# A change to a kernel

A Trainium2 kernel in raw Bass. Each change is traced through the code before it is run; then its result is given, and at the end why.

## The inputs

From the reference program:

~~~python
kernel_name = 'mk_adj_resnorm_d2_adj_r2_4f6245'
~~~

The reference program's inputs, by name, type and shape:

~~~text
x: float32 [16, 512, 256]
adj: int32 [16, 512, 512]
L0_gnn_W1: float32 [256, 512]
L0_gnn_att_src1: float32 [4, 128]
L0_gnn_att_dst1: float32 [4, 128]
L0_gnn_b1: float32 [512]
L0_gnn_W2: float32 [512, 256]
L0_gnn_att_src2: float32 [1, 256]
L0_gnn_att_dst2: float32 [1, 256]
L0_gnn_b2: float32 [256]
L1_gnn_W: float32 [256, 256]
L1_gnn_a: float32 [512, 1]
~~~

## The kernel

This version passes the check below. Parts that the changes do not touch are left out, as marked.

~~~python
from contextlib import ExitStack
import concourse.bass as bass
from concourse import mybir
P = 128
F32 = mybir.dt.float32
BF16 = mybir.dt.bfloat16
I32 = mybir.dt.int32
ALU = mybir.AluOpType
ACT = mybir.ActivationFunctionType
MASKED = -9.0e15
SLOPE = 0.2
EPS = 1e-5
LOWEST = -3.0e38
class Unit:
    def __init__(self, kind, index, per_batch, batch, parity, half):
        self.kind = kind
        self.index = index
        self.batch = batch
        self.parity = parity
        self.half = half
        self.per_batch = per_batch
        self.flow = "x" if kind == "h" else kind
    def count(self, per_unit, done):
        return self.batch * (self.per_batch * per_unit) + (self.index * per_unit + done)
def gat_kernel(nc, x, adj, W1, as1, ad1, b1, W2, as2, ad2, b2, W3, a3, out):
    B, N, D = x.shape
    HF = W1.shape[1]
    H, F = as1.shape
    NB = N // P
    KD = D // P
    KH = HF // P
    DO = W2.shape[1]
    DX = DO + 2
    FOLDS = 2 * KD * H + 2 * KH + 2 * KD + 2
    assert F == P and N == 512 and KH == H and DO == D and W3.shape[1] == DO
    with ExitStack() as ctx:
# ... lines 37 to 42 left out
        ident = sb("ident", [P, P])
# ... lines 44 to 46 left out
        w1 = sb("w1", [P, KD, HF])
        w2 = sb("w2", [P, KH, DX])
        w3 = sb("w3", [P, KD, DX])
        src1 = sb("src1", [P, KD, 97])
        dst1 = sb("dst1", [P, KD, H])
# ... lines 52 to 55 left out
        x_in = sb("x_in", [P, 2, NB, D])
# ... lines 57 to 59 left out
        val1 = sb("val1", [P, 2, NB, HF])
        col1 = sb("col1", [P, 2, NB, H])
        adj_in = sb("adj_in", [P, NB, N], I32)
        mask_n = sb("mask_n", [P, NB, N], BF16)
        x_t = sb("x_t", [P, KD, N])
        rows1 = sb("rows1", [97, N])
        row1 = sb("row1", [P, H, N])
        low1 = sb("low1", [P, H, N])
        h_t = sb("h_t", [P, KH, N])
        val2 = sb("val2", [P, NB, DX])
        val3 = sb("val3", [P, NB, DX])
        cols2 = sb("cols2", [P, NB])
        cols3 = sb("cols3", [P, NB])
        rows2 = sb("rows2", [1, N])
        rows3 = sb("rows3", [1, N])
        row2 = sb("row2", [P, N])
        row3 = sb("row3", [P, N])
        low2 = sb("low2", [P, N])
        low3 = sb("low3", [P, N])
        xb2 = sb("xb2", [P, NB, D])
        res1 = sb("res1", [P, NB, D])
        x1 = sb("x1", [P, NB, D])
        x1_t = sb("x1_t", [P, KD, N])
        act3 = sb("act3", [P, NB, D])
# ... lines 84 to 89 left out
        score = sb("score", [P, 2, NB, N])
        prob = sb("prob", [P, NB, N])
        top = sb("top", [P, 2, NB])
        zsum = sb("zsum", [P, 2, NB])
        zinv = sb("zinv", [P, 2, NB])
# ... lines 95 to 97 left out
        bT = [bank("bT0"), bank("bT1")]
        bU = [bank("bU0"), bank("bU1")]
        bG = [bank("bG0"), bank("bG1")]
        bR = bank("bR")
        bS = bank("bS")
# ... lines 103 to 112 left out
        x_loaded = [sem("x_loaded0"), sem("x_loaded1")]
        out_stored = sem("out_stored")
        mask_made = sem("mask_made")
        masks_turned = sem("masks_turned")
        masks_out = sem("masks_out")
        diag_saved = sem("diag_saved")
        mask_ready = sem("mask_ready")
        xt_turned = sem("xt_turned")
        xt_ready = sem("xt_ready")
        rows1_done = sem("rows1_done")
        cols1_done = sem("cols1_done")
        rows1_ready = sem("rows1_ready")
        row1_ready = sem("row1_ready")
        low1_ready = sem("low1_ready")
        col1_ready = sem("col1_ready")
        val1_done = sem("val1_done")
        val1_ready = sem("val1_ready")
        val2_done = sem("val2_done")
        val2_ready = sem("val2_ready")
        rows2_done = sem("rows2_done")
        rows2_ready = sem("rows2_ready")
        row2_ready = sem("row2_ready")
        low2_ready = sem("low2_ready")
        cols2_ready = sem("cols2_ready")
        val3_done = sem("val3_done")
        val3_ready = sem("val3_ready")
        rows3_done = sem("rows3_done")
        rows3_ready = sem("rows3_ready")
        row3_ready = sem("row3_ready")
        low3_ready = sem("low3_ready")
        cols3_ready = sem("cols3_ready")
        x1t_turned = sem("x1t_turned")
        x1t_ready = sem("x1t_ready")
        mask_copied = sem("mask_copied")
        diag_back = sem("diag_back")
        flows = ("x", "L2", "L3")
        leaky_ready = {f: sem(f"leaky_ready_{f}") for f in flows}
        y_ready = {f: sem(f"y_ready_{f}") for f in flows}
        e_ready = {f: sem(f"e_ready_{f}") for f in flows}
        zinv_ready = {f: sem(f"zinv_ready_{f}") for f in flows}
        scaled = {f: sem(f"scaled_{f}") for f in ("x", "L3")}
        turned = {f: sem(f"turned_{f}") for f in ("x", "L2")}
        prob_ready = {f: sem(f"prob_ready_{f}") for f in ("x", "L2")}
        att_done = {f: sem(f"att_done_{f}") for f in flows}
# ... lines 157 to 159 left out
        h_ready = sem("h_ready")
        xb2_ready = sem("xb2_ready")
        res1_ready = sem("res1_ready")
        stats1 = sem("stats1")
        moments1 = sem("moments1")
        var1 = sem("var1")
        rstd1 = sem("rstd1")
        x1_ready = sem("x1_ready")
        act3_ready = sem("act3_ready")
        leaky3_ready = sem("leaky3_ready")
        res2_ready = sem("res2_ready")
        stats2 = sem("stats2")
        moments2 = sem("moments2")
        var2 = sem("var2")
        rstd2 = sem("rstd2")
        y_out_ready = sem("y_out_ready")
# ... lines 176 to 189 stand in the diff
                body(n, n % 2, n)
            with engine.Fori(1, 1 + pairs) as pair:
                body(pair * 2 + 1, 1, None)
                body(pair * 2 + 2, 0, None)
            for n in range(3 + 2 * pairs, B + 2):
                body(n, n % 2, n)
        class At:
            def __init__(self, n_at):
                inside = n_at is None
                self.heads = inside or n_at < B
                self.tail = inside or 1 <= n_at <= B
# ... lines 201 to 208 stand in the diff
        def _(sp):
            def load(n, p, at_start):
                if not at_start:
                    sp.wait_ge(mask_made, n * NB)
                sp.dma_start(adj_in[:], adj[n].rearrange("(b p) s -> p b s", p=P)).then_inc(adj_loaded, 16)
            def load_x(n, p, waits):
                if waits:
                    sp.wait_ge(xb2_ready, n - 1)
                sp.dma_start(x_in[:, p], x[n].rearrange("(b p) f -> p b f", p=P)).then_inc(x_loaded[p], 16)
# ... lines 218 to 222 left out
            sp.dma_start(w2[:, :, 0:DO], W2.rearrange("(k p) n -> p k n", p=P)).then_inc(weights_in, 16)
            sp.dma_start(att2s, as2.to_broadcast([P, DO])).then_inc(weights_in, 16)
            sp.dma_start(att2d, ad2.to_broadcast([P, DO])).then_inc(weights_in, 16)
            sp.dma_start(w3[:, :, 0:DO], W3.rearrange("(k p) n -> p k n", p=P)).then_inc(weights_in, 16)
            sp.dma_start(att3, a3.rearrange("(o a) c -> o (a c)", o=1).to_broadcast([P, 2 * DO])).then_inc(weights_in, 16)
            sp.dma_start(bias2[:], b2.rearrange("(o a) -> o a", o=1).to_broadcast([P, DO])).then_inc(weights_in, 16)
            with nc.allow_non_contiguous_dma(reason="512 words, once"):
                sp.dma_start(bias1[:], b1.rearrange("(h p) -> p h", p=P)).then_inc(weights_in, 16)
            def body(n, p, n_at):
# ... lines 232 to 238 stand in the diff
            steps(sp, body)
            sp.wait_ge(out_stored, 16 * B)
        @block.gpsimd
        def _(pool):
            nc.gpsimd.memset(ident[:], 0.0).then_inc(const0, 1)
            nc.gpsimd.memset(off_diag[:], 1.0).then_inc(const0, 1)
            nc.gpsimd.memset(neg_half[:], -0.5).then_inc(consts, 1)
            nc.gpsimd.memset(src1[:], 0.0).then_inc(consts, 1)
# ... lines 247 to 253 left out
            def make_mask(n, at_start):
# ... lines 255 to 257 left out
                settle(pool)
                for b in range(NB):
                    nc.gpsimd.tensor_scalar(mask_n[:, b], adj_in[:, b], 0, MASKED, ALU.is_le, ALU.mult).then_inc(mask_made, 1)
            def fix_diag(n, p):
                blocks = mask_t[p][:].rearrange("p (b c) -> p b c", c=N + P)[:, :, 0:P]
                pool.wait_ge(masks_out, (n + 1) * 2)
                settle(pool)
                nc.gpsimd.tensor_copy(diag[:, p], blocks).then_inc(diag_saved, 1)
# ... lines 266 to 283 stand in the diff
                nc.gpsimd.tensor_scalar(var_eps[:, which], moments[:, which, :, 1], EPS, 1.0, ALU.add, ALU.mult).then_inc(var_sem, 1)
                pool.wait_ge(var_sem, m + 1)
# ... lines 286 to 309 stand in the diff
                        pool.wait_ge(res1_ready, (n - 1) * NB)
# ... lines 311 to 320 stand in the diff
                    nc.gpsimd.tensor_copy(mask3[:, 0:NB * N], mask_t[q][:, 0:NB * N]).then_inc(mask_copied, 1)
                    pool.wait_ge(mask_copied, n)
# ... lines 323 to 351 stand in the diff
                            dd = 2 * g + d
# ... lines 353 to 386 stand in the diff
                        pe.wait_ge(evacuated, m * NB + b - 1)
                    else:
                        pe.wait_ge(before[0], before[1] + b)
                    for k in range(K):
                        if b == 0:
                            pe.wait_ge(ready, m * K + k + 1)
                        ins = nc.tensor.matmul(bG[b % 2][:, 0:DX], values_t[:, k, b * P:(b + 1) * P], weight[:, k],
                                               start=(k == 0), stop=(k == K - 1))
                    ins.then_inc(done, 1)
                pe.wait_ge(rows_free[0], rows_free[1])
                for b in range(NB):
                    pe.wait_ge(evacuated, m * NB + b + 1)
                    ins = nc.tensor.transpose(bR[0:1, b * P:(b + 1) * P], values[:, b, DO:DO + 1], ident[:])
                ins.then_inc(rows_done, 1)
            def turn(u, free):
                for s in range(NB):
# ... lines 403 to 407 left out
                    for d in range(NB):
# ... lines 409 to 413 left out
                        ins = nc.tensor.transpose(bT[s % 2][:, d * P:(d + 1) * P],
                                                  score[:, u.half, d, s * P:(s + 1) * P], ident[:])
                    ins.then_inc(turned[u.flow], 1)
            def attend_head(u):
                to = bU[u.index % 2]
                for s in range(NB):
                    pe.wait_ge(prob_ready["x"], u.count(NB, s + 1))
                    ins = nc.tensor.matmul(to[:], val1[:, u.parity, s, u.index * P:(u.index + 1) * P], prob[:, s],
                                           start=(s == 0), stop=(s == NB - 1))
                ins.then_inc(att_done["x"], 1)
            def attend_tail(u, left, right):
                for g in range(2):
                    for d in range(2 * g, 2 * g + 2):
                        for s in range(NB):
                            ins = nc.tensor.matmul(bU[g][:, (d % 2) * DO:(d % 2 + 1) * DO],
                                                   left[:, s, d * P:(d + 1) * P], right[:, s, 0:DO],
                                                   start=(s == 0), stop=(s == NB - 1))
# ... lines 431 to 511 stand in the diff
                                     scale=-1.0).then_inc(elu_r_ready, 1)
                act.wait_ge(elu_r_ready, u.count(1, 1))
                if not (isinstance(u.batch, int) and u.batch == 0 and u.index == 0):
                    act.wait_ge(h_ready, u.count(1, 0))
                nc.scalar.activation(elu_e[:], elu_r[:], ACT.Exp, scale=-1.0).then_inc(elu_e_ready, 1)
            def prepare_masks(n, p):
                for g in range(2):
                    act.wait_ge(masks_turned, n * 2 + g + 1)
                    nc.scalar.copy(mask_t[p][:, 2 * g * N:2 * (g + 1) * N], bG[g][:].bitcast(BF16)).then_inc(masks_out, 1)
            def prepare_x(n):
                for k in range(KD):
                    act.wait_ge(xt_turned, n * KD + k + 1)
                    nc.scalar.copy(x_t[:, k], bG[k][:]).then_inc(xt_ready, 1)
            def prepare_rows(n, first):
                act.wait_ge(rows1_done, n + 1)
                if not first:
                    act.wait_ge(row1_ready, n * H)
                nc.scalar.copy(rows1[:], bR[0:97, :]).then_inc(rows1_ready, 1)
            def values_out(m, done, values, ready):
# ... lines 531 to 554 stand in the diff
                    values_out(n - 1, val2_done, val2, val2_ready)
                    act.wait_ge(rows2_done, n)
                    if at.old:
# ... lines 558 to 588 stand in the diff
            dve.wait_ge(weights_in, 160)
            dve.wait_ge(consts, 5)
            def fold(w, a, to):
                nc.vector.tensor_tensor_reduce(junk[:, 0:w.shape[-1]], w, a, 1.0, 0.0, ALU.mult, ALU.add, to).then_inc(folded, 1)
# ... lines 593 to 595 left out
            for k in range(KD):
# ... lines 597 to 600 left out
            for k in range(KH):
                fold(w2[:, k, 0:DO], att2s, w2[:, k, DO:DO + 1])
                fold(w2[:, k, 0:DO], att2d, w2[:, k, DO + 1:DO + 2])
            for k in range(KD):
                fold(w3[:, k, 0:DO], att3[:, 0:DO], w3[:, k, DO:DO + 1])
                fold(w3[:, k, 0:DO], att3[:, DO:2 * DO], w3[:, k, DO + 1:DO + 2])
            nc.vector.tensor_scalar(bias1_neg[:], bias1[:], -1.0, None, ALU.mult).then_inc(folded, 1)
            nc.vector.tensor_scalar(bias1_one[:], bias1[:], 1.0, None, ALU.add).then_inc(folded, 1)
            def col1_out(n, p):
# ... lines 610 to 619 stand in the diff
                        .then_inc(leaky_ready[u.flow], 1)
                def add_mask(b):
                    mask = (mask3 if u.kind == "L3" else mask_t[u.parity])[:, b * N:(b + 1) * N]
                    dve.wait_ge(leaky_ready[u.flow], u.count(NB, b + 1))
                    settle(dve)
                    nc.vector.tensor_tensor_reduce(score[:, u.half, b], mask, score[:, u.half, b], -1.0, -LOWEST,
                                                   ALU.add, ALU.min, top[:, u.half, b:b + 1]).then_inc(y_ready[u.flow], 1)
                leaky(0)
                for b in range(1, NB):
                    leaky(b)
                    add_mask(b - 1)
                add_mask(NB - 1)
            def invert(u):
                dve.wait_ge(e_ready[u.flow], u.count(NB, NB))
                nc.vector.reciprocal(zinv[:, u.half], zsum[:, u.half]).then_inc(zinv_ready[u.flow], 1)
                dve.wait_ge(zinv_ready[u.flow], u.count(1, 1))
            def scale_head(u):
                invert(u)
                for b in range(NB):
                    nc.vector.tensor_scalar(score[:, u.half, b], score[:, u.half, b], zinv[:, u.half, b:b + 1], None,
                                            ALU.mult).then_inc(scaled["x"], 1)
            def elu_out(u):
                k = u.index
                dve.wait_ge(elu_e_ready, u.count(1, 1))
                nc.vector.scalar_tensor_tensor(elu_p[:], bU[k % 2][:], bias1_one[:, k:k + 1], elu_e[:], ALU.add, ALU.max)\
                    .then_inc(elu_p_ready, 1)
                dve.wait_ge(elu_p_ready, u.count(1, 1))
                nc.vector.tensor_scalar(h_t[:, k], elu_p[:], -1.0, None, ALU.add).then_inc(h_ready, 1)
            def norm_stats(m, which, res, stats_sem, moments_sem):
                for b in range(NB):
                    nc.vector.bn_stats(stats[:, which, b], res[:, b]).then_inc(stats_sem, 1)
                for b in range(NB):
                    dve.wait_ge(stats_sem, m * NB + b + 1)
                    settle(dve)
                    nc.vector.bn_aggr(moments[:, which, b], stats[:, which, b]).then_inc(moments_sem, 1)
            def norm_out(m, which, res, rstd_sem, to, done):
                dve.wait_ge(rstd_sem, m + 1)
                for b in range(NB):
# ... lines 658 to 677 stand in the diff
                        cut = act3[:, 2 * g:2 * g + 2].rearrange("p b f -> p (b f)")
                        nc.vector.tensor_tensor(cut, bU[g][:], cut, ALU.max).then_inc(leaky3_ready, 1)
                    dve.wait_ge(leaky3_ready, (n - 1) * 2)
                    nc.vector.tensor_tensor(res2[:].rearrange("p b f -> p (b f)"), act3[:].rearrange("p b f -> p (b f)"),
# ... lines 682 to 717 stand in the diff
                        dve.wait_ge(att_done["L2"], (n - 1) * 2 + b // 2 + 1)
                        nc.vector.scalar_tensor_tensor(res1[:, b], bU[b // 2][:, (b % 2) * DO:(b % 2 + 1) * DO],
                                                       zinv[:, l2.half, b:b + 1], xb2[:, b], ALU.mult, ALU.add)\
                            .then_inc(res1_ready, 1)
# ... lines 722 to 760 stand in the diff
def kernel(**inputs):
    import numpy as _np
    import concourse.bacc as _bacc
# ... lines 764 to 776 left out
~~~

## The check

Each version is built for the chip and then run in the instruction-level simulator with its race detector on. The run must end, and the outputs must be finite and agree with the reference within bounds. A version can fail by a data race, a semaphore race, a deadlock, NaN or inf, wrong values, a read of memory that it has not written, or a refusal by the build. The simulator fills memory that was never written with NaN and refuses most reads of bytes that still belong to an earlier tile.

## Change 1, to the kernel above

~~~diff
--- before.py
+++ after.py
@@ -176,14 +176,9 @@
         def settle(engine):
             engine.nop(nofuse=True)
         def plan(n, p):
-            h = [Unit("h", k, H, n, p, (0, 1, 1, 0)[k]) for k in range(H)]
-            l2 = Unit("L2", 0, 1, n - 1, 1 - p, 0)
-            l3 = Unit("L3", 0, 1, n - 1, 1 - p, 1)
-            l3_before = Unit("L3", 0, 1, n - 2, p, 1)
-            return [(h[0], l3_before), (h[1], h[0]), (l2, h[1]), (h[2], l2), (h[3], h[2]), (l3, h[3])]
-        def runs(u, n_at):
-            lag = {"h": 0, "L2": 1, "L3": 1}[u.kind]
-            return n_at is None or 0 <= n_at - lag < B
+            h = [Unit("h", k, H, n, p, (0, 0, 0, 1)[k]) for k in range(H)]
+            h3_before = Unit("h", H - 1, H, n - 1, 1 - p, 1)
+            return h3_before, h, Unit("L2", 0, 1, n - 1, 1 - p, 1), Unit("L3", 0, 1, n - 2, p, 1)
         def steps(engine, body):
             pairs = (B - 4) // 2
             for n in range(0, 3):
@@ -201,8 +196,6 @@
                 self.old = inside or 2 <= n_at
                 self.older = inside or 3 <= n_at
                 self.prepare = inside or n_at + 1 < B
-                self.first = n_at == 0
-                self.second = n_at == 1
                 self.num = n_at
         block = ctx.enter_context(nc.Block())
         @block.sync
@@ -232,7 +225,7 @@
                 at = At(n_at)
                 if at.prepare:
                     load(n + 1, 1 - p, False)
-                    load_x(n + 1, 1 - p, not at.first)
+                    load_x(n + 1, 1 - p, at.tail)
                 if at.old:
                     sp.wait_ge(y_out_ready, (n - 1) * NB)
                     sp.dma_start(out[n - 2].rearrange("(b p) f -> p b f", p=P), y_out[:]).then_inc(out_stored, 16)
@@ -266,18 +259,28 @@
                 pool.wait_ge(diag_saved, n + 1)
                 for b in range(NB):
                     nc.gpsimd.tensor_tensor(blocks[:, b], blocks[:, b], off_diag[:], ALU.mult).then_inc(mask_ready, 1)
-            def spread_rows(n, at_start):
-                pool.wait_ge(rows1_ready, n + 1)
                 pool.wait_ge(mask_ready, (n + 1) * NB)
-                for h in range(H):
-                    if not at_start:
-                        pool.wait_ge(y_ready["x"], ((n - 1) * H + h + 1) * NB)
-                    settle(pool)
-                    nc.gpsimd.partition_broadcast(row1[:, h], rows1[32 * h:32 * h + 1, :], P).then_inc(row1_ready, 1)
-                    pool.wait_ge(row1_ready, n * H + h + 1)
-                    settle(pool)
-                    nc.gpsimd.tensor_scalar(low1[:, h], row1[:, h], SLOPE, 1.0, ALU.mult, ALU.mult).then_inc(low1_ready, 1)
-                    pool.wait_ge(low1_ready, n * H + h + 1)
+            def spread_row(n, h, at_start):
+                if h == 0:
+                    pool.wait_ge(rows1_ready, n + 1)
+                if not at_start:
+                    pool.wait_ge(y_ready["x"], ((n - 1) * H + h + 1) * NB)
+                settle(pool)
+                nc.gpsimd.partition_broadcast(row1[:, h], rows1[32 * h:32 * h + 1, :], P).then_inc(row1_ready, 1)
+                pool.wait_ge(row1_ready, n * H + h + 1)
+                settle(pool)
+                nc.gpsimd.tensor_scalar(low1[:, h], row1[:, h], SLOPE, 1.0, ALU.mult, ALU.mult).then_inc(low1_ready, 1)
+                pool.wait_ge(low1_ready, n * H + h + 1)
+            def spread_tail(m, rows_ready, rows, row, row_sem, low, low_sem, kind, waits):
+                pool.wait_ge(rows_ready, m + 1)
+                if waits:
+                    pool.wait_ge(y_ready[kind], m * NB)
+                settle(pool)
+                nc.gpsimd.partition_broadcast(row[:], rows[:], P).then_inc(row_sem, 1)
+                pool.wait_ge(row_sem, m + 1)
+                settle(pool)
+                nc.gpsimd.tensor_scalar(low[:], row[:], SLOPE, 1.0, ALU.mult, ALU.mult).then_inc(low_sem, 1)
+                pool.wait_ge(low_sem, m + 1)
             def norm_scale(m, which, moments_sem, var_sem, rstd_sem, dve_done, waits):
                 pool.wait_ge(moments_sem, (m + 1) * NB)
                 settle(pool)
@@ -286,24 +289,15 @@
                 if waits:
                     pool.wait_ge(dve_done, m * NB)
                 nc.gpsimd.tensor_tensor(rstd[:, which], var_eps[:, which], neg_half[:], ALU.pow).then_inc(rstd_sem, 1)
+                pool.wait_ge(rstd_sem, m + 1)
             make_mask(0, True)
+            for h in range(H):
+                spread_row(0, h, True)
             fix_diag(0, 0)
-            spread_rows(0, True)
             def body(n, p, n_at):
                 at = At(n_at)
                 q = 1 - p
-                if at.old:
-                    norm_scale(n - 2, 1, moments2, var2, rstd2, y_out_ready, at.older)
-                if at.tail:
-                    pool.wait_ge(rows2_ready, n)
-                    if at.old:
-                        pool.wait_ge(y_ready["L2"], (n - 1) * NB)
-                        pool.wait_ge(rstd2, n - 1)
-                    settle(pool)
-                    nc.gpsimd.partition_broadcast(row2[:], rows2[:], P).then_inc(row2_ready, 1)
-                    pool.wait_ge(row2_ready, n)
-                    settle(pool)
-                    nc.gpsimd.tensor_scalar(low2[:], row2[:], SLOPE, 1.0, ALU.mult, ALU.mult).then_inc(low2_ready, 1)
+                if at.tail:
                     pool.wait_ge(x_loaded[q], (n - (1 + q)) * 8 + 16)
                     pool.wait_ge(weights_in, 160)
                     if at.old:
@@ -311,10 +305,14 @@
                     for b in range(NB):
                         ins = nc.gpsimd.tensor_tensor(xb2[:, b], x_in[:, q, b], bias2[:], ALU.add)
                     ins.then_inc(xb2_ready, 1)
+                    pool.wait_ge(xb2_ready, n)
+                if at.old:
+                    spread_tail(n - 2, rows3_ready, rows3, row3, row3_ready, low3, low3_ready, "L3", at.older)
+                if at.tail:
+                    spread_tail(n - 1, rows2_ready, rows2, row2, row2_ready, low2, low2_ready, "L2", at.old)
                 if at.prepare:
                     make_mask(n + 1, False)
                 if at.tail:
-                    norm_scale(n - 1, 0, moments1, var1, rstd1, x1_ready, at.old)
                     if at.old:
                         pool.wait_ge(y_ready["L3"], (n - 1) * NB)
                     settle(pool)
@@ -323,29 +321,56 @@
                     settle(pool)
                     nc.gpsimd.tensor_copy(mask3[:].rearrange("p (b c) -> p b c", c=N + P)[:, :, 0:P],
                                           diag[:, q]).then_inc(diag_back, 1)
-                    pool.wait_ge(y_ready["L2"], n * NB)
-                    pool.wait_ge(rows3_ready, n)
                     pool.wait_ge(diag_back, n)
-                    if at.old:
-                        pool.wait_ge(y_ready["L3"], (n - 1) * NB)
-                    settle(pool)
-                    nc.gpsimd.partition_broadcast(row3[:], rows3[:], P).then_inc(row3_ready, 1)
-                    pool.wait_ge(row3_ready, n)
-                    settle(pool)
-                    nc.gpsimd.tensor_scalar(low3[:], row3[:], SLOPE, 1.0, ALU.mult, ALU.mult).then_inc(low3_ready, 1)
-                if at.prepare:
+                if at.old:
+                    norm_scale(n - 2, 1, moments2, var2, rstd2, y_out_ready, at.older)
+                if at.prepare:
+                    pool.wait_ge(mask_made, (n + 2) * NB)
+                    spread_row(n + 1, 0, False)
+                    spread_row(n + 1, 1, False)
                     fix_diag(n + 1, q)
-                    spread_rows(n + 1, False)
+                    spread_row(n + 1, 2, False)
+                if at.tail:
+                    norm_scale(n - 1, 0, moments1, var1, rstd1, x1_ready, at.old)
+                if at.prepare:
+                    spread_row(n + 1, 3, False)
             steps(pool, body)
         @block.tensor
         def _(pe):
-            def prepare(n, p, first, tail):
+            def turn_x(n, p, before):
+                pe.wait_ge(x_loaded[p], (n - p) * 8 + 16)
+                for k in range(KD):
+                    if before:
+                        pe.wait_ge(before[0], before[1] + k)
+                    for b in range(NB):
+                        ins = nc.tensor.transpose(bG[k][:, b * P:(b + 1) * P], x_in[:, p, b, k * P:(k + 1) * P], ident[:])
+                    ins.then_inc(xt_turned, 1)
+            def scores_1(n, before):
+                pe.wait_ge(xt_ready, (n + 1) * KD)
+                if before:
+                    pe.wait_ge(before[0], before[1])
+                for k in range(KD):
+                    ins = nc.tensor.matmul(bR[0:97, :], src1[:, k], x_t[:, k], start=(k == 0), stop=(k == KD - 1))
+                ins.then_inc(rows1_done, 1)
+                if before:
+                    pe.wait_ge(col1_ready, n)
+                for b in range(NB):
+                    for k in range(KD):
+                        ins = nc.tensor.matmul(bS[:, b * H:(b + 1) * H], x_t[:, k, b * P:(b + 1) * P], dst1[:, k],
+                                               start=(k == 0), stop=(k == KD - 1))
+                ins.then_inc(cols1_done, 1)
+            def values_1(n, blocks):
+                for b in blocks:
+                    if b >= 2:
+                        pe.wait_ge(masks_out, n * 2 + b - 1)
+                    for k in range(KD):
+                        ins = nc.tensor.matmul(bG[b % 2][:], x_t[:, k, b * P:(b + 1) * P], w1[:, k],
+                                               start=(k == 0), stop=(k == KD - 1))
+                    ins.then_inc(val1_done, 1)
+            def turn_masks(n):
                 pe.wait_ge(mask_made, (n + 1) * NB)
                 for g in range(2):
-                    if tail:
-                        pe.wait_ge(val3_ready, (n - 1) * NB - 1 + g)
-                    elif not first:
-                        pe.wait_ge(val1_ready, n * NB - 1 + g)
+                    pe.wait_ge(val1_ready, n * NB + g + 1)
                     to = bG[g][:].bitcast(BF16)
                     for d in range(2):
                         for s in range(NB):
@@ -353,34 +378,6 @@
                             ins = nc.tensor.transpose(to[:, d * N + s * P:d * N + (s + 1) * P],
                                                       mask_n[:, s, dd * P:(dd + 1) * P], ident_b[:])
                     ins.then_inc(masks_turned, 1)
-                pe.wait_ge(x_loaded[p], (n - p) * 8 + 16)
-                for k in range(KD):
-                    pe.wait_ge(masks_out, n * 2 + k + 1)
-                    for b in range(NB):
-                        ins = nc.tensor.transpose(bG[k][:, b * P:(b + 1) * P], x_in[:, p, b, k * P:(k + 1) * P], ident[:])
-                    ins.then_inc(xt_turned, 1)
-                pe.wait_ge(xt_ready, (n + 1) * KD)
-                if tail:
-                    pe.wait_ge(rows3_ready, n - 1)
-                elif not first:
-                    pe.wait_ge(rows1_ready, n)
-                for k in range(KD):
-                    ins = nc.tensor.matmul(bR[0:97, :], src1[:, k], x_t[:, k], start=(k == 0), stop=(k == KD - 1))
-                ins.then_inc(rows1_done, 1)
-                if not first:
-                    pe.wait_ge(col1_ready, n)
-                for b in range(NB):
-                    for k in range(KD):
-                        ins = nc.tensor.matmul(bS[:, b * H:(b + 1) * H], x_t[:, k, b * P:(b + 1) * P], dst1[:, k],
-                                               start=(k == 0), stop=(k == KD - 1))
-                ins.then_inc(cols1_done, 1)
-                for b in range(NB):
-                    if b >= 2:
-                        pe.wait_ge(val1_ready, n * NB + b - 1)
-                    for k in range(KD):
-                        ins = nc.tensor.matmul(bG[b % 2][:], x_t[:, k, b * P:(b + 1) * P], w1[:, k],
-                                               start=(k == 0), stop=(k == KD - 1))
-                    ins.then_inc(val1_done, 1)
             def project(m, values_t, ready, weight, K, done, evacuated, before, rows_done, rows_free, values):
                 for b in range(NB):
                     if b >= 2:
@@ -431,81 +428,106 @@
                     ins.then_inc(att_done[u.flow], 1)
             pe.wait_ge(consts, 5)
             pe.wait_ge(folded, FOLDS)
-            prepare(0, 0, True, False)
+            turn_x(0, 0, None)
+            scores_1(0, None)
+            values_1(0, (0, 1))
+            turn_masks(0)
+            values_1(0, (2, 3))
             def body(n, p, n_at):
                 at = At(n_at)
                 q = 1 - p
-                units = plan(n, p)
-                h = [units[0][0], units[1][0], units[3][0], units[4][0]]
-                l2, l3, l3_before = units[2][0], units[5][0], units[0][1]
-                if at.old:
-                    pe.wait_ge(scaled["L3"], l3_before.count(NB, NB))
+                h3_before, h, l2, l3 = plan(n, p)
+                if at.old:
+                    for k in range(KD):
+                        if at.heads:
+                            pe.wait_ge(val1_ready, (n + 1) * NB - 1 + k)
+                        else:
+                            pe.wait_ge(val2_ready, (n - 1) * NB - 1 + k)
+                        for b in range(NB):
+                            if k == 0:
+                                pe.wait_ge(x1_ready, (n - 2) * NB + b + 1)
+                            ins = nc.tensor.transpose(bG[k][:, b * P:(b + 1) * P], x1[:, b, k * P:(k + 1) * P], ident[:])
+                        ins.then_inc(x1t_turned, 1)
+                if at.tail:
+                    turn(h3_before, (prob_ready["x"], h3_before.count(NB, 0) - 1))
+                if at.old:
+                    project(n - 2, x1_t, x1t_ready, w3, KD, val3_done, val3_ready, (x1t_ready, (n - 2) * KD + 1),
+                            rows3_done, (rows1_ready, n + 1) if at.heads else (rows2_ready, n - 1), val3)
+                if at.tail:
+                    if at.old:
+                        pe.wait_ge(res1_ready, (n - 1) * NB)
+                    else:
+                        pe.wait_ge(h_ready, (n - 1) * H + 2)
+                    attend_head(h3_before)
+                if at.heads:
+                    turn(h[0], (prob_ready["x"], h[0].count(NB, 0) - 1) if at.tail else None)
+                if at.tail:
+                    project(n - 1, h_t, h_ready, w2, KH, val2_done, val2_ready,
+                            (val3_ready, (n - 1) * NB - 1) if at.old else (val1_ready, (n + 1) * NB - 1),
+                            rows2_done, (rows3_ready, n - 1) if at.old else (rows1_ready, n + 1), val2)
+                if at.heads:
                     if at.tail:
+                        pe.wait_ge(h_ready, (n - 1) * H + 3)
+                    pe.wait_ge(val1_ready, (n + 1) * NB)
+                    attend_head(h[0])
+                if at.prepare:
+                    turn_x(n + 1, q, (val2_ready, n * NB - 1) if at.tail else (val1_ready, (n + 1) * NB - 1))
+                if at.old:
+                    pe.wait_ge(scaled["L3"], l3.count(NB, NB))
+                    if at.heads:
+                        pe.wait_ge(h_ready, n * H + 1)
+                    elif at.tail:
                         pe.wait_ge(h_ready, n * H)
                     else:
                         pe.wait_ge(res1_ready, (n - 1) * NB)
-                    attend_tail(l3_before, score[:, l3_before.half], val3)
-                if at.tail:
-                    before = (val1_ready, (n + 1) * NB - 1) if at.heads else (val3_ready, (n - 1) * NB - 1)
-                    rows_free = (rows1_ready, n + 1) if at.heads else (rows3_ready, n - 1)
-                    project(n - 1, h_t, h_ready, w2, KH, val2_done, val2_ready, before, rows2_done, rows_free, val2)
-                if at.heads:
-                    turn(h[0], None if at.first else (prob_ready["x"], h[0].batch * (H * NB) - 1))
-                    pe.wait_ge(val1_ready, (n + 1) * NB)
+                    attend_tail(l3, score[:, l3.half], val3)
+                if at.prepare:
+                    scores_1(n + 1, (rows2_ready, n) if at.tail else (rows1_ready, n + 1))
+                if at.heads:
+                    turn(h[1], (prob_ready["x"], h[1].count(NB, 0) - 1))
+                if at.prepare:
+                    values_1(n + 1, (0, 1))
+                if at.heads:
                     if at.old:
                         pe.wait_ge(leaky3_ready, (n - 1) * 2)
-                    elif at.second:
+                    elif at.tail:
                         pe.wait_ge(h_ready, n * H)
-                    attend_head(h[0])
-                    turn(h[1], (prob_ready["x"], h[0].count(NB, NB) - 1))
                     attend_head(h[1])
                 if at.tail:
                     turn(l2, (prob_ready["x"], h[1].count(NB, NB) - 1) if at.heads else
-                         (prob_ready["x"], n * (H * NB) - 1))
+                         (prob_ready["x"], h3_before.count(NB, NB) - 1))
+                if at.prepare:
+                    turn_masks(n + 1)
+                if at.tail:
                     pe.wait_ge(prob_ready["L2"], l2.count(NB, NB))
                     if at.heads:
                         pe.wait_ge(h_ready, n * H + 2)
-                    elif at.old:
+                    else:
                         pe.wait_ge(leaky3_ready, (n - 1) * 2)
                     attend_tail(l2, prob, val2)
                 if at.heads:
                     turn(h[2], (prob_ready["L2"], l2.count(NB, NB) - 1) if at.tail else
-                         (prob_ready["x"], h[1].count(NB, NB) - 1))
+                         (prob_ready["x"], h[2].count(NB, 0) - 1))
+                if at.prepare:
+                    values_1(n + 1, (2, 3))
+                if at.heads:
                     if at.tail:
                         pe.wait_ge(res1_ready, n * NB)
                     else:
                         pe.wait_ge(h_ready, n * H + 1)
                     attend_head(h[2])
-                if at.tail:
-                    for k in range(KD):
-                        pe.wait_ge(val2_ready, n * NB - 1 + k)
-                        for b in range(NB):
-                            if k == 0:
-                                pe.wait_ge(x1_ready, (n - 1) * NB + b + 1)
-                            ins = nc.tensor.transpose(bG[k][:, b * P:(b + 1) * P], x1[:, b, k * P:(k + 1) * P], ident[:])
-                        ins.then_inc(x1t_turned, 1)
-                    project(n - 1, x1_t, x1t_ready, w3, KD, val3_done, val3_ready, (x1t_ready, (n - 1) * KD + 1),
-                            rows3_done, (rows2_ready, n), val3)
-                if at.prepare:
-                    prepare(n + 1, q, False, at.tail)
-                if at.heads:
-                    turn(h[3], (prob_ready["x"], h[2].count(NB, NB) - 1))
-                    if not at.tail:
-                        pe.wait_ge(h_ready, n * H + 2)
-                    attend_head(h[3])
             steps(pe, body)
         @block.scalar
         def _(act):
-            def slot(front, back):
-                for b in range(NB):
-                    if back:
-                        act.wait_ge(turned[back.flow], back.count(NB, b + 1))
-                        nc.scalar.copy(prob[:, b], bT[b % 2][:]).then_inc(prob_ready[back.flow], 1)
-                    if front:
-                        i = front.half
-                        act.wait_ge(y_ready[front.flow], front.count(NB, b + 1))
-                        nc.scalar.activation(score[:, i, b], score[:, i, b], ACT.Exp, bias=top[:, i, b:b + 1], scale=-1.0,
-                                             accum_out=zsum[:, i, b:b + 1]).then_inc(e_ready[front.flow], 1)
+            def prob_out(u):
+                for s in range(NB):
+                    act.wait_ge(turned[u.flow], u.count(NB, s + 1))
+                    nc.scalar.copy(prob[:, s], bT[s % 2][:]).then_inc(prob_ready[u.flow], 1)
+            def exps(u):
+                for b in range(NB):
+                    act.wait_ge(y_ready[u.flow], u.count(NB, b + 1))
+                    nc.scalar.activation(score[:, u.half, b], score[:, u.half, b], ACT.Exp, bias=top[:, u.half, b:b + 1],
+                                         scale=-1.0, accum_out=zsum[:, u.half, b:b + 1]).then_inc(e_ready[u.flow], 1)
             def elu(u):
                 act.wait_ge(att_done["x"], u.count(1, 1))
                 nc.scalar.activation(elu_r[:], bU[u.index % 2][:], ACT.Relu, bias=bias1_neg[:, u.index:u.index + 1],
@@ -531,24 +553,42 @@
                 for b in range(NB):
                     act.wait_ge(done, m * NB + b + 1)
                     nc.scalar.copy(values[:, b], bG[b % 2][:, 0:DX]).then_inc(ready, 1)
+            def val1_out(n, p, blocks):
+                for b in blocks:
+                    act.wait_ge(val1_done, n * NB + b + 1)
+                    nc.scalar.copy(val1[:, p, b], bG[b % 2][:]).then_inc(val1_ready, 1)
             act.wait_ge(folded, FOLDS)
-            prepare_masks(0, 0)
             prepare_x(0)
             prepare_rows(0, True)
+            val1_out(0, 0, (0, 1))
+            prepare_masks(0, 0)
+            val1_out(0, 0, (2, 3))
             def body(n, p, n_at):
                 at = At(n_at)
                 q = 1 - p
-                units = plan(n, p)
-                h = [units[0][0], units[1][0], units[3][0], units[4][0]]
-                l2, l3, l3_before = units[2][0], units[5][0], units[0][1]
-                slot(h[0] if at.heads else None, None)
+                h3_before, h, l2, l3 = plan(n, p)
+                if at.old:
+                    for k in range(KD):
+                        act.wait_ge(x1t_turned, (n - 2) * KD + k + 1)
+                        nc.scalar.copy(x1_t[:, k], bG[k][:]).then_inc(x1t_ready, 1)
+                if at.tail:
+                    prob_out(h3_before)
                 if at.old:
                     if at.older:
-                        act.wait_ge(res2_ready, n - 2)
-                    for g in range(2):
-                        act.wait_ge(att_done["L3"], l3_before.count(2, g + 1))
-                        nc.scalar.activation(act3[:, 2 * g:2 * g + 2].rearrange("p b f -> p (b f)"), bU[g][:], ACT.Copy,
-                                             scale=SLOPE).then_inc(act3_ready, 1)
+                        act.wait_ge(att_done["L3"], (n - 2) * 2)
+                    values_out(n - 2, val3_done, val3, val3_ready)
+                    act.wait_ge(rows3_done, n - 1)
+                    if at.older:
+                        act.wait_ge(row3_ready, n - 2)
+                    nc.scalar.copy(rows3[:], bR[0:1, :]).then_inc(rows3_ready, 1)
+                if at.heads:
+                    exps(h[0])
+                if at.tail:
+                    elu(h3_before)
+                if at.heads:
+                    prob_out(h[0])
+                if at.old:
+                    exps(l3)
                 if at.tail:
                     if at.old:
                         act.wait_ge(att_done["L2"], (n - 1) * 2)
@@ -558,31 +598,43 @@
                         act.wait_ge(row2_ready, n - 1)
                     nc.scalar.copy(rows2[:], bR[0:1, :]).then_inc(rows2_ready, 1)
                 if at.heads:
-                    slot(h[1], h[0])
                     elu(h[0])
-                slot(l2 if at.tail else None, h[1] if at.heads else None)
+                if at.prepare:
+                    prepare_x(n + 1)
+                if at.heads:
+                    exps(h[1])
+                if at.old:
+                    if at.older:
+                        act.wait_ge(res2_ready, n - 2)
+                    for g in range(2):
+                        act.wait_ge(att_done["L3"], l3.count(2, g + 1))
+                        nc.scalar.activation(act3[:, 2 * g:2 * g + 2].rearrange("p b f -> p (b f)"), bU[g][:], ACT.Copy,
+                                             scale=SLOPE).then_inc(act3_ready, 1)
+                if at.prepare:
+                    prepare_rows(n + 1, False)
+                if at.heads:
+                    prob_out(h[1])
+                if at.prepare:
+                    val1_out(n + 1, q, (0, 1))
+                if at.tail:
+                    exps(l2)
                 if at.heads:
                     elu(h[1])
-                slot(h[2] if at.heads else None, l2 if at.tail else None)
-                if at.heads:
-                    slot(h[3], h[2])
-                    elu(h[2])
-                if at.tail:
-                    values_out(n - 1, val3_done, val3, val3_ready)
-                    act.wait_ge(rows3_done, n)
-                    if at.old:
-                        act.wait_ge(row3_ready, n - 1)
-                    nc.scalar.copy(rows3[:], bR[0:1, :]).then_inc(rows3_ready, 1)
+                if at.tail:
+                    prob_out(l2)
                 if at.prepare:
                     if at.tail:
                         act.wait_ge(y_ready["L2"], n * NB)
                         act.wait_ge(diag_back, n)
                     prepare_masks(n + 1, q)
-                    prepare_x(n + 1)
-                    prepare_rows(n + 1, False)
-                slot(l3 if at.tail else None, h[3] if at.heads else None)
-                if at.heads:
-                    elu(h[3])
+                if at.heads:
+                    exps(h[2])
+                    prob_out(h[2])
+                if at.prepare:
+                    val1_out(n + 1, q, (2, 3))
+                if at.heads:
+                    exps(h[3])
+                    elu(h[2])
             steps(act, body)
         @block.vector
         def _(dve):
@@ -610,10 +662,6 @@
                 dve.wait_ge(cols1_done, n + 1)
                 nc.vector.tensor_scalar(col1[:, p].rearrange("p b h -> p (b h)"), bS[:, 0:NB * H], SLOPE - 1, None,
                                         ALU.mult).then_inc(col1_ready, 1)
-            def val1_out(n, p):
-                for b in range(NB):
-                    dve.wait_ge(val1_done, n * NB + b + 1)
-                    nc.vector.tensor_copy(val1[:, p, b], bG[b % 2][:]).then_inc(val1_ready, 1)
             def front(u, row, low, col):
                 def leaky(b):
                     nc.vector.scalar_tensor_tensor(score[:, u.half, b], low, col(b), row, ALU.add, ALU.max)\
@@ -658,20 +706,54 @@
                     nc.vector.tensor_scalar(to[:, b], res[:, b], moments[:, which, b, 0:1], rstd[:, which, b:b + 1],
                                             ALU.subtract, ALU.mult).then_inc(done, 1)
             col1_out(0, 0)
-            val1_out(0, 0)
             def body(n, p, n_at):
                 at = At(n_at)
                 q = 1 - p
-                units = plan(n, p)
-                h = [units[0][0], units[1][0], units[3][0], units[4][0]]
-                l2, l3, l3_before = units[2][0], units[5][0], units[0][1]
+                h3_before, h, l2, l3 = plan(n, p)
                 def front_head(u):
                     dve.wait_ge(low1_ready, u.count(1, 1))
                     front(u, row1[:, u.index], low1[:, u.index], lambda b: col1[:, u.parity, b, u.index:u.index + 1])
+                def front_tail(u, low_sem, ready, values, cols, cols_sem, row, low):
+                    dve.wait_ge(low_sem, u.batch + 1)
+                    dve.wait_ge(ready, u.count(NB, NB))
+                    nc.vector.tensor_scalar(cols[:], values[:, :, DO + 1], SLOPE - 1, None, ALU.mult).then_inc(cols_sem, 1)
+                    dve.wait_ge(cols_sem, u.batch + 1)
+                    front(u, row[:], low[:], lambda b: cols[:, b:b + 1])
+                if at.tail:
+                    scale_head(h3_before)
                 if at.heads:
                     dve.wait_ge(mask_ready, (n + 1) * NB)
-                    dve.wait_ge(col1_ready, n + 1)
+                    if at.tail:
+                        dve.wait_ge(turned["x"], h3_before.count(NB, 0))
                     front_head(h[0])
+                if at.tail:
+                    elu_out(h3_before)
+                if at.heads:
+                    scale_head(h[0])
+                if at.old:
+                    if at.tail:
+                        dve.wait_ge(turned["x"], h3_before.count(NB, NB))
+                    else:
+                        dve.wait_ge(turned["L2"], (n - 1) * NB)
+                    dve.wait_ge(diag_back, n - 1)
+                    front_tail(l3, low3_ready, val3_ready, val3, cols3, cols3_ready, row3, low3)
+                if at.heads:
+                    if at.tail:
+                        dve.wait_ge(val2_done, n * NB)
+                    elu_out(h[0])
+                if at.old:
+                    invert(l3)
+                    dve.wait_ge(rows3_done, n - 1)
+                    for b in range(NB):
+                        nc.vector.tensor_scalar(val3[:, b, 0:DO], val3[:, b, 0:DO], zinv[:, l3.half, b:b + 1], None,
+                                                ALU.mult).then_inc(scaled["L3"], 1)
+                if at.heads:
+                    dve.wait_ge(turned["x"], h[0].count(NB, NB))
+                    front_head(h[1])
+                if at.prepare:
+                    col1_out(n + 1, q)
+                if at.heads:
+                    scale_head(h[1])
                 if at.old:
                     for g in range(2):
                         dve.wait_ge(act3_ready, (n - 2) * 2 + g + 1)
@@ -682,36 +764,24 @@
                                             x1[:].rearrange("p b f -> p (b f)"), ALU.add).then_inc(res2_ready, 1)
                     dve.wait_ge(res2_ready, n - 1)
                     norm_stats(n - 2, 1, res2, stats2, moments2)
-                if at.heads:
-                    scale_head(h[0])
+                if at.tail:
+                    if at.old:
+                        dve.wait_ge(att_done["L3"], (n - 1) * 2)
+                    else:
+                        dve.wait_ge(turned["x"], h3_before.count(NB, NB))
+                    front_tail(l2, low2_ready, val2_ready, val2, cols2, cols2_ready, row2, low2)
                 if at.old:
                     if at.older:
                         dve.wait_ge(out_stored, (n - 2) * 16)
                     norm_out(n - 2, 1, res2, rstd2, y_out, y_out_ready)
                 if at.heads:
-                    if at.old:
-                        dve.wait_ge(att_done["L3"], (n - 1) * 2)
-                    elif at.second:
-                        dve.wait_ge(att_done["x"], n * H)
-                    front_head(h[1])
-                    scale_head(h[1])
-                    if not at.first:
-                        dve.wait_ge(val2_done, n * NB)
-                    elu_out(h[0])
-                if at.tail:
-                    dve.wait_ge(low2_ready, n)
-                    dve.wait_ge(val2_ready, n * NB)
-                    nc.vector.tensor_scalar(cols2[:], val2[:, :, DO + 1], SLOPE - 1, None, ALU.mult).then_inc(cols2_ready, 1)
-                    dve.wait_ge(cols2_ready, n)
-                    if at.heads:
-                        dve.wait_ge(turned["x"], h[0].count(NB, NB))
-                    front(l2, row2[:], low2[:], lambda b: cols2[:, b:b + 1])
+                    elu_out(h[1])
+                if at.tail:
                     invert(l2)
-                if at.heads:
-                    elu_out(h[1])
                 if at.heads:
                     dve.wait_ge(turned["x"], h[1].count(NB, NB))
                     front_head(h[2])
+                    scale_head(h[2])
                 if at.tail:
                     dve.wait_ge(xb2_ready, n)
                     for b in range(NB):
@@ -722,39 +792,15 @@
                     dve.wait_ge(res1_ready, n * NB)
                     norm_stats(n - 1, 0, res1, stats1, moments1)
                 if at.heads:
-                    scale_head(h[2])
-                if at.tail:
-                    norm_out(n - 1, 0, res1, rstd1, x1, x1_ready)
-                if at.heads:
                     if at.tail:
                         dve.wait_ge(turned["L2"], l2.count(NB, NB))
                     front_head(h[3])
                 if at.tail:
-                    for k in range(KD):
-                        dve.wait_ge(x1t_turned, (n - 1) * KD + k + 1)
-                        nc.vector.tensor_copy(x1_t[:, k], bG[k][:]).then_inc(x1t_ready, 1)
-                if at.heads:
-                    scale_head(h[3])
+                    if at.old:
+                        dve.wait_ge(x1t_turned, (n - 1) * KD)
+                    norm_out(n - 1, 0, res1, rstd1, x1, x1_ready)
+                if at.heads:
                     elu_out(h[2])
-                if at.prepare:
-                    col1_out(n + 1, q)
-                    val1_out(n + 1, q)
-                if at.tail:
-                    dve.wait_ge(diag_back, n)
-                    dve.wait_ge(low3_ready, n)
-                    dve.wait_ge(val3_ready, n * NB)
-                    nc.vector.tensor_scalar(cols3[:], val3[:, :, DO + 1], SLOPE - 1, None, ALU.mult).then_inc(cols3_ready, 1)
-                    dve.wait_ge(cols3_ready, n)
-                    if at.heads:
-                        dve.wait_ge(turned["x"], h[2].count(NB, NB))
-                    front(l3, row3[:], low3[:], lambda b: cols3[:, b:b + 1])
-                    invert(l3)
-                    dve.wait_ge(rows3_done, n)
-                    for b in range(NB):
-                        nc.vector.tensor_scalar(val3[:, b, 0:DO], val3[:, b, 0:DO], zinv[:, l3.half, b:b + 1], None,
-                                                ALU.mult).then_inc(scaled["L3"], 1)
-                if at.heads:
-                    elu_out(h[3])
             steps(dve, body)
 _INS = ['x', 'adj', 'L0_gnn_W1', 'L0_gnn_att_src1', 'L0_gnn_att_dst1', 'L0_gnn_b1', 'L0_gnn_W2', 'L0_gnn_att_src2',
         'L0_gnn_att_dst2', 'L0_gnn_b2', 'L1_gnn_W', 'L1_gnn_a']
~~~

### Trace

1. Hunks in order.
- `plan`: halves become h0, h1, h2 = 0 and h3, L2, L3 = 1. L3 now lags two batches.
- `At` and `load_x`: the guard becomes `at.tail`.
- Pool: `spread_rows` is split into `spread_row`, `spread_tail` is added, and the body is reordered (row1/low1, row2/low2, row3/low3, mask3, rstd).
- PE: `prepare` is split into `turn_x`, `scores_1`, `values_1`, `turn_masks`. The body is reordered over bG, bR, bS, bT, bU.
- ACT: `slot` becomes `prob_out` and `exps`. `val1_out` and the x1_t copies move here from DVE.
- DVE: reordered. `dve.wait_ge(col1_ready, n + 1)` before the first front is gone, and `front_tail` is added.

2. Do the prologues block? PE runs turn_x(0), scores_1(0), values 0 and 1, masks, values 2 and 3. ACT evacuates x, rows, values 0 and 1, masks, values 2 and 3. `turn_masks` waits val1_ready 1, then 2. Blocks 2 and 3 wait masks_out 1, then 2. Pool makes the mask, spreads the rows after rows1_ready 1, and fixes the diagonal after masks_out 2. No cycle.

3. bG reuse in a middle body n. The x1 transposes wait val1_ready 4(n+1)-1+k, so blocks 2 and 3 of batch n are already copied. val3 waits x1t_ready 2(n-2)+1+b, val2 waits val3_ready 4(n-1)-1+b, turn_x waits val2_ready 4n-1+k, and values_1 follows xt_ready. Masks wait val1_ready 4(n+1)+g+1, and values 2 and 3 wait masks_out. At n=1 the val2 project waits val1_ready 7+b. At n=B and n=B+1 the x1 transposes use val2_ready 4(n-1)-1+k. Each is the last earlier reader of its bank.

4. bR and bS. bR goes rows1 -> rows3 -> rows2 -> rows1, guarded by rows1_ready n+1, rows3_ready n-1 and rows2_ready n. At B and B+1, rows3 uses rows2_ready n-1, the last copy made. bS waits col1_ready from the preceding batch. Closed.

5. bU. h3_before into bU[1] waits res1_ready 4(n-1), or h_ready 2 at n=1. h0 waits h_ready 4(n-1)+3. L3 waits h_ready 4n+1, which is after h3_before's output on DVE. h1 waits leaky3_ready. L2 waits h_ready 4n+2 and h2 waits res1_ready 4n. At n=1, h1 waits h_ready 4. At n=B, L3 waits 4n and L2 waits leaky3_ready. Closed.

6. Score halves. Half 0: h0 waits all earlier x turns (`h3_before.count(NB, 0)`), h1 waits h0's turns, h2 waits h1's. Half 1: L3 waits h3_before's turns, L2 waits att_done L3, h3 waits turned L2. At n=1, L2 waits h3_before's turns. At B+1, L3 waits turned L2. zinv half 1 is inverted for L2 and read for res1 before h3_before's next inversion. Closed.

7. prob. `prob_out(h[1])` follows `elu(h[0])`, which waited att_done. `prob_out(l2)` follows `elu(h[1])`. `prob_out(h[2])` has no att_done L2 wait, but it waits turned x of h2, issued by PE after `attend_tail(l2, ...)`. The Trainium skill's TensorE page says matmuls complete in program order, so that increment follows the reads of prob. Closed.

8. Could the body deadlock?
- ACT exps(h0) needs DVE front h0, which precedes elu_out(h3_before). scale h0 then lets PE turn h0.
- val2 blocks 2 and 3 need ACT past exps(l3). DVE front_tail(l3) stands before the val2_done wait, and low3 needs only rows3_ready, already produced.
- prepare_x needs turn_x, before attend_tail(l3), whose scaled L3 needs e_ready L3 from the earlier exps.
- col1_out(n+1) needs scores_1, which follows attend_tail(l3), ready by then.
- L2's front needs low2 and att_done L3, both earlier. ACT reaches elu(h1) only after exps(l2), and DVE emits that front before elu_out(h1).
- masks_out needs make_mask(n+1), L2's y and diag_back n. Pool reaches these before the row spreads.
- norm_scale(n-1, 0) comes after masks_out and y of h2, both reachable, and DVE asks for rstd1 only after front h3.
No cycle; the n=0 body is a subset.

9. Other buffers. h_t[0] is rewritten after val2_done 4n. x1 is rewritten after x1t_turned 2(n-1), and the residual read on DVE precedes that. val3 waits att_done L3 2(n-2). val1[q] is rewritten after elu(h3_before) waited its attention. mask3 is copied after y_ready L3 4(n-1), and L3 reads it after diag_back n-1. mask_t[q] waits y_ready L2 4n and diag_back n. x_in[q] waits xb2_ready n. Its PE reader precedes res1_ready through later PE work; at n=1 Pool has already passed rows1_ready. Closed.

10. The removed wait: who orders col1 before the first front? The write is `nc.vector.tensor_scalar(col1[:, p]... ).then_inc(col1_ready, 1)`, in `col1_out(0, 0)`. The next DVE work, at n=0, is `dve.wait_ge(mask_ready, (n + 1) * NB)` = 4, then `dve.wait_ge(low1_ready, u.count(1, 1))` = 1, then leaky(0), which reads `col1[:, u.parity, b, ...]` as its per-partition scalar. No tail branch runs and no DVE instruction lies between.

11. Is the order carried indirectly? mask_ready 4 comes from Pool after masks_out, from ACT after masks_turned, from PE after mask_made and val1_ready. low1_ready comes from Pool after rows1_ready. Neither path waits col1_ready. PE first waits col1_ready in scores_1(1), whose results no wait before front h0 uses. So no semaphore path exists for batch 0.

12. Does queue order suffice? The Trainium skill's VectorE page says the DRAIN does not make a same-engine read-after-write safe, and its measured case is a [P,1] statistic used as the next op's scalar, exactly this form. The other printed DVE read-after-writes carry an own-engine wait or a path, among them zinv_ready, elu_p_ready, `cols_sem` in `front_tail`, and moments through Pool. For later batches, DVE work and waits stand between col1_out(n+1) and its first reader, so the sharp case is n=0.

13. Weighing. Banks, halves and wait counts close. The only open access is batch 0's read of col1 by h0's front, certain on every schedule because no wait covers it. In time the mask path probably gives the write room, so values would likely be right and a detector judging by elapsed time could let it through. A detector judging by synchronization should report a race on col1. The forecast is a data race, with real doubt about whether same-engine pairs are reported.

Verdict before the run: it fails with a data race (chance of passing: 35 in 100).

### Result

The version failed with a data race.

~~~text
RaceCondition: Single-core race (core 0)
READ(col1) without proper synchronization with prior op WRITE(col1) which is DVE instruction #59, but this READ is only synchronized with DVE instructions through #58.
Prior Instruction I-4050 : DVE TensorScalarPtr wait:S[cols1_done]>=1 out=[dt.float32@col1_set:[[32, 128], [1, 16]]] in=[dt.float32@bS_set:[[512, 128], [1, 16]], -0.8] op0=AluOpType.mult reverse0=False op1=AluOpType.bypass reverse1=False apply_transpose=False is_tensor_scalar_addr=False is_scalar_tensor_tensor=False is_tensor_tensor_scan=False negate_second_output=False  update:S[col1_ready]++1
Current Instruction I-4053 : DVE TensorScalarPtr wait:S[low1_ready]>=1 out=[dt.float32@score_set:[[4096, 128], [1, 512]]] in=[dt.float32@low1_set:[[2048, 128], [1, 512]], dt.float32@col1_set:[[32, 128], [1, 1]], dt.float32@row1_set:[[2048, 128], [1, 512]]] op0=AluOpType.add reverse0=False op1=AluOpType.max reverse1=False apply_transpose=False is_tensor_scalar_addr=False is_scalar_tensor_tensor=True is_tensor_tensor_scan=False negate_second_output=False  update:S[leaky_ready_x]++1
~~~

## Trying a fix

Steps 10 and 11 found this: WRITE(col1), DVE #59, is I-4050 in `col1_out(0, 0)`; READ(col1), I-4053, is the first leaky and waits only low1_ready, leaving it synchronized through #58. The repair puts a col1_ready wait back before `front_head(h[0])`.

~~~diff
--- before.py
+++ after.py
@@ -724,4 +724,5 @@
                 if at.heads:
                     dve.wait_ge(mask_ready, (n + 1) * NB)
+                    dve.wait_ge(col1_ready, n + 1)
                     if at.tail:
                         dve.wait_ge(turned["x"], h3_before.count(NB, 0))
~~~

After batch n's `col1_out`, col1_ready stands at n + 1, so the wait orders that write before all four heads read it. In body 0 the increment comes from the prologue; later it comes from the preceding body. The awaited write always stands earlier on DVE, so no deadlock is added. The remaining risk is a second fault in the large reordering, hidden because the run stopped at batch 0; the bank, half and buffer guards recount cleanly. Chance of passing: 86 in 100.

The patched version passed the check.

The pass confirms that the restored wait closes the reported race and that the simulator found no second fault; the patched version was not run on a chip. It cures the fault with one true edge and keeps the whole reordering, giving up only the wait's removal. No other place needs mending in the printed lines.

## Why change 1 failed

The rule, from the message and backed by the Trainium skill's VectorE page, is that a DVE read of what an earlier DVE instruction wrote needs a wait that covers the writer's completion, or an explicit drain. Before the change, `dve.wait_ge(col1_ready, n + 1)` ahead of the first front protected this read.

That page measured a stale [P,1] scalar between consecutive unsynchronised DVE ops. Here the mask chain delays the read and may give the write time to land, but nothing guarantees it. Whether a chip would read stale data is unclear.

The trace in hindsight. Steps 10 and 11 decided it, and both hold.

Step 6 is false in "h0 waits all earlier x turns": `h3_before.count(NB, 0)` is 16(n-1)+12, which leaves out h3_before's own four turns. Those read half 1, so half 0 is still protected.

Step 8 is false in "low3 needs only rows3_ready": when `at.older` holds, `spread_tail` also waits `y_ready["L3"]` at 4(n-2). The preceding body raises that count, so no cycle follows.

Step 13's doubt about a detector judging by elapsed time was a guess. The message settles it: this same-engine pair is reported by synchronisation. The patched version's pass supports the closings of banks, halves and deadlock in the simulator.

To carry over. When a reordering of a DVE stream drops a wait on the engine's own semaphore, check every read that the wait covered, whether as a [P,1] scalar or as a tensor. Trace whether a remaining wait descends from the completion of that write or of a later DVE compute instruction. Include the first trip, where skipped branches can leave the writer directly before its reader.
